# A change to a kernel

A Trainium2 kernel in Tile for eight cores. Each change is traced through the code before it is run; then its result is given, and at the end why.

## The inputs

From the reference program:

~~~python
kernel_name = 'mk_audio_tower_d1_tok_audfeat1024_r4_675259'
~~~

The reference program's inputs, by name, type and shape, before any split over the cores:

~~~text
x: bfloat16 [8, 750, 256]
L0_tok_W: bfloat16 [256, 768]
L0_tok_b: bfloat16 [256]
L0_attn_Wk: bfloat16 [256, 256]
L0_attn_Wq: bfloat16 [256, 256]
L0_attn_Wv: bfloat16 [256, 256]
L0_attn_Wp: bfloat16 [256, 256]
L0_attn_bp: bfloat16 [256]
L0_ffn_w1: bfloat16 [4, 256, 1024]
L0_ffn_b1: bfloat16 [4, 1024]
L0_ffn_w2: bfloat16 [4, 1024, 256]
L0_ffn_b2: bfloat16 [4, 256]
L0_ffn_wr: bfloat16 [256, 4]
L0_ffn_br: bfloat16 [4]
~~~

## The kernel

This version passes the check below.

~~~python
import numpy as np
import ml_dtypes
import concourse.bass as bass
import concourse.tile as tile
from concourse import mybir
from concourse.libnrt import PhysicalAddress, get_dma_mask_from_physical, logical_to_physical_core_id
BF = mybir.dt.bfloat16
F32 = mybir.dt.float32
ACT = mybir.ActivationFunctionType
ALU = mybir.AluOpType
AX = mybir.AxisListType
ENG = mybir.EngineType
T = 744
TS = [128, 128, 128, 128, 128, 104]
Q0 = [0, 384]
QN = [384, 360]
EXP_SET = "natural_log_exp_and_others"
GELU_SET = "gelu_and_others"
def input_shard_spec():
    return {"x": (("core_a", "core_b", "hbm"), None, None)}
def _consts():
    ident = np.eye(128, dtype=np.float32)
    mix = np.zeros((3, 128, 128), np.float32)
    onesp = np.zeros((3, 128, 128), np.float32)
    for k in range(3):
        for a in range(4):
            for b in range(4):
                if a != b:
                    mix[k, 32 * a, 32 * b + k] = 1.0
        for b in range(4):
            onesp[k, 0:4, 32 * b + k] = 1.0
    row0 = np.zeros((128, 128), np.float32)
    row0[0, :] = 1.0
    return np.concatenate([ident, row0, *mix, *onesp], axis=1).astype(ml_dtypes.bfloat16)
def _cf():
    p = np.arange(128)
    even = ((p % 32) < 16).astype(np.float32)
    tri = np.zeros((4, 4), np.float32)
    for e in range(4):
        for j in range(e):
            tri[e, j] = 1.0
    eps = np.full((128, 1), 1e-5, np.float32)
    hm = (p[:, None] // 16 == np.arange(8)[None, :]).astype(np.float32)
    return np.concatenate(
        [even[:, None], 1 - even[:, None], np.tile(tri.reshape(1, 16), (128, 1)), eps, hm], axis=1
    ).astype(np.float32)
def kernel(tc, ins, outs):
    nc = tc.nc
    out = outs[0]
    x = ins["x"]
    V, S, G, PE = nc.vector, nc.scalar, nc.gpsimd, nc.tensor
    cdram = nc.inline_tensor(_consts(), name="kconst_bf")
    cfdram = nc.inline_tensor(_cf(), name="kconst_f")
    with (
        tc.sbuf_pool(name="per", bufs=1) as per,
        tc.sbuf_pool(name="work", bufs=2) as work,
        tc.sbuf_pool(name="pp", bufs=3) as pp,
        tc.psum_pool(name="psS", bufs=2) as psS,
        tc.psum_pool(name="psO", bufs=1) as psO,
        tc.psum_pool(name="psM", bufs=1) as psM,
        tc.psum_pool(name="psF", bufs=2) as psF,
    ):
        cb = per.tile([128, 8, 128], BF, name="cb")
        cf = per.tile([128, 27], F32, name="cf")
        xs = per.tile([128, 6, 256], BF, name="xs")
        tw = per.tile([128, 2, 768], BF, name="tw")
        aw = per.tile([128, 4, 2, 256], BF, name="aw")
        w1 = [per.tile([128, 2, 1024], BF, name=f"w1_{e}") for e in range(4)]
        w2 = [per.tile([128, 8, 256], BF, name=f"w2_{e}") for e in range(4)]
        b1r = per.tile([32, 128], BF, name="b1r")
        b2r = per.tile([4, 256], BF, name="b2r")
        wr = per.tile([128, 2, 4], BF, name="wr")
        bb = per.tile([128, 2, 256], BF, name="bb")
        brb = per.tile([128, 4], BF, name="brb")
        xT = [per.tile([128, 2, 512], BF, name="xTa"), per.tile([128, 2, 384], BF, name="xTb")]
        twT = per.tile([128, 6, 256], BF, name="twT")
        awT = [per.tile([128, 2, 256], BF, name=f"awT{i}") for i in range(4)]
        h = [per.tile([128, 256], F32, name=f"h{i}") for i in range(6)]
        h2 = [per.tile([128, 256], F32, name=f"hr{i}") for i in range(6)]
        lgs = [per.tile([128, 3, 4], F32, name=f"lgs{i}") for i in range(2)]
        sels = [per.tile([128, 3, 4], F32, name=f"sels{i}") for i in range(2)]
        anchor = [per.tile([128, 1], F32, name=f"anc{i}") for i in range(2)]
        hn = [per.tile([128, 3, 256], BF, name=f"hn{i}") for i in range(2)]
        hnT = [per.tile([128, 2, 384], BF, name=f"hnT{i}") for i in range(2)]
        qT = [per.tile([128, 2, 384], BF, name=f"qT{i}") for i in range(2)]
        kT = [per.tile([128, 2, 2, 384], BF, name=f"kT{i}") for i in range(2)]
        v1 = [per.tile([128, 3, 16, 17], BF, name=f"v1_{i}") for i in range(2)]
        b1c = per.tile([128, 32], F32, name="b1c")
        gpad = per.tile([128, 32], BF, name="gpad")
        cg = per.tile([128, 256], BF, name="cg")
        dmat = per.tile([128, 3, 256], BF, name="dmat")
        y = [per.tile([128, 3, 256], BF, name=f"y{i}") for i in range(2)]
        yT = [per.tile([128, 2, 384], BF, name=f"yT{i}") for i in range(2)]
        xnT = [per.tile([128, 2, 384], BF, name=f"xnT{i}") for i in range(2)]
        gt = [per.tile([128, 3, 4], F32, name=f"gt{i}") for i in range(2)]
        gp = [per.tile([128, 4, 32], BF, name=f"gp{i}") for i in range(2)]
        ot = [per.tile([128, 3, 256], BF, name=f"ot{i}") for i in range(2)]
        hT = [[per.tile([128, 8, 384], BF, name=f"hT{e}")] for e in range(4)]
        rcs = [per.tile([128, 2, 3, 8, 1], F32, name=f"rc{i}") for i in range(2)]
        flag = [per.tile([1, 1], mybir.dt.int32, name=f"flag{i}") for i in range(2)]
        every = per.tile([128, 8, 6, 256], BF, name="every")
        warm = per.tile([128, 512], BF, name="warm")
        V.memset(warm[:], 0.0)
        nc.sync.dma_start(xs[:, 0:2, :], x[0, 0:256, :].rearrange("(t p) d -> p t d", p=128))
        nc.scalar.dma_start(cb[:, 0:2, :], cdram[:, 0:256].rearrange("p (k c) -> p k c", c=128))
        nc.sync.dma_start(xs[:, 2:4, :], x[0, 256:512, :].rearrange("(t p) d -> p t d", p=128))
        nc.scalar.dma_start(tw[:], ins["L0_tok_W"][:, :].rearrange("(c p) d -> p c d", p=128))
        for i, n in ((0, "Wq"), (1, "Wk"), (2, "Wv"), (3, "Wp")):
            nc.sync.dma_start(aw[:, i, :, :], ins["L0_attn_" + n][:, :].rearrange("(c p) d -> p c d", p=128))
        V.memset(bb[:], 0.0)
        G.dma_start(cf[:], cfdram[:, :])
        nc.sync.dma_start(bb[0:1, 0, :], ins["L0_tok_b"][:].unsqueeze(0))
        nc.sync.dma_start(xs[:, 4, :], x[0, 512:640, :])
        nc.sync.dma_start(xs[0:110, 5, :], x[0, 640:750, :])
        nc.sync.dma_start(bb[0:1, 1, :], ins["L0_attn_bp"][:].unsqueeze(0))
        nc.sync.dma_start(b1r[:], ins["L0_ffn_b1"][:, :].rearrange("e (m p) -> (e m) p", p=128))
        nc.sync.dma_start(wr[:], ins["L0_ffn_wr"][:, :].rearrange("(c p) e -> p c e", p=128))
        nc.sync.dma_start(brb[:], ins["L0_ffn_br"][:].unsqueeze(0).broadcast_to([128, 4]))
        for e in range(4):
            nc.sync.dma_start(w1[e][:], ins["L0_ffn_w1"][e, :, :].rearrange("(c p) h -> p c h", p=128))
        nc.sync.dma_start(b2r[:], ins["L0_ffn_b2"][:, :])
        nc.sync.dma_start(cb[:, 2:8, :], cdram[:, 256:1024].rearrange("p (k c) -> p k c", c=128))
        for e in range(4):
            nc.sync.dma_start(w2[e][:], ins["L0_ffn_w2"][e, :, :].rearrange("(m p) d -> p m d", p=128))
        ident = cb[:, 0, :]
        row0 = cb[:, 1, :]
        onesc = per.tile([128, 1], BF, name="onesc")
        V.memset(onesc[:], 1.0)
        V.memset(v1[0][:, :, :, 16:17], 1.0)
        V.memset(v1[1][:, :, :, 16:17], 1.0)
        G.memset(cg[:], 0.0)
        G.memset(gp[0][:], 0.0)
        G.memset(gp[1][:], 0.0)
        G.memset(ot[1][:, 2, :], 0.0)
        V.memset(rcs[0][:], 1.0)
        V.memset(rcs[1][:], 1.0)
        man = tc.manual_schedule(engines={ENG.Activation})
        man.__enter__()
        S.preload_act_table_set(EXP_SET)
        def big(dt=F32, n=512):
            return psS.tile([128, 2, n], dt, name="S", tag="S")
        def misc(shape, dt=F32):
            return psM.tile(shape, dt, name="m", tag="m")
        def fbank(shape, dt=F32):
            return psF.tile(shape, dt, name="f", tag="f")
        def xpose_x(g):
            tl = range(0, 4) if g == 0 else range(4, 6)
            p = big(BF, 1024) if g == 0 else misc([128, 2, 256], BF)
            for c in range(2):
                for k, i in enumerate(tl):
                    n = 128 if i < 5 else 110
                    PE.transpose(p[:, c, k * 128:k * 128 + n], xs[0:n, i, c * 128:(c + 1) * 128], ident[0:n, 0:n])
            w = 512 if g == 0 else 238
            if g == 0:
                V.tensor_copy(xT[0][:, 0, :], p[:, 0, 0:w])
                S.copy(xT[0][:, 1, :], p[:, 1, 0:w])
            else:
                V.tensor_copy(xT[1][:, :, 0:128], xT[0][:, :, 384:512])
                V.tensor_copy(xT[1][:, :, 128:128 + w], p[:, :, 0:w])
        def xpose_tw():
            p = big(BF, 1024)
            for o in range(2):
                for k in range(6):
                    PE.transpose(p[:, o, k * 128:(k + 1) * 128], tw[:, o, k * 128:(k + 1) * 128], ident)
            V.tensor_copy(twT[:, :, 0:128], p[:, 0, 0:768].rearrange("p (k o) -> p k o", k=6))
            S.copy(twT[:, :, 128:256], p[:, 1, 0:768].rearrange("p (k o) -> p k o", k=6))
        def xpose_aw(w0, e0, e1):
            p = big(BF, 1024)
            for m in range(2):
                for o in range(2):
                    for c in range(2):
                        PE.transpose(p[:, m, (c * 2 + o) * 128:(c * 2 + o + 1) * 128], aw[:, w0 + m, o, c * 128:(c + 1) * 128], ident)
            for m, e in ((0, e0), (1, e1)):
                dst, src = awT[w0 + m][:].rearrange("p c q -> p (c q)"), p[:, m, 0:512]
                if e == "v":
                    V.tensor_copy(dst, src)
                else:
                    S.copy(dst, src)
        def conv(hf, w):
            st = work.tile([128, 3, 6], F32, name="st")
            mv = work.tile([128, 3, 2], F32, name="mv")
            rs = work.tile([128, 3], F32, name="rs")
            if hf == 1:
                V.memset(mv[:], 1.0)
            for k in range(3):
                n = TS[3 * hf + k]
                hk = h[3 * hf + k]
                p = fbank([128, 256])
                pk = p[0:n, :]
                PE.matmul(pk, row0[:, 0:n], bb[:, 0, :], start=True, stop=False)
                for j in range(3):
                    for c in range(2):
                        t0 = k * 128 + 3 * j
                        PE.matmul(pk, xT[hf][:, c, t0:t0 + n], twT[:, j * 2 + c, :], start=False, stop=(j == 2 and c == 1))
                V.bn_stats(st[0:n, k, :], pk)
                if hf == 0:
                    S.copy(hk[0:n, :], pk)
                else:
                    V.tensor_copy(hk[0:n, :], pk)
                V.bn_aggr(mv[0:n, k, :], st[0:n, k, :])
            S.activation(rs[:], mv[:, :, 1], ACT.Ln, bias=cf[:, 18:19])
            S.activation(rs[:], rs[:], ACT.Exp, scale=-0.5)
            for k in range(3):
                n = TS[3 * hf + k]
                V.tensor_scalar(hn[hf][0:n, k, :], h[3 * hf + k][0:n, :], mv[0:n, k, 0:1], rs[0:n, k:k + 1], op0=ALU.subtract, op1=ALU.mult)
        def xpose(dst, src, hf, psum):
            for c in range(2):
                for k in range(3):
                    n = TS[3 * hf + k]
                    PE.transpose(psum[:, c, k * 128:k * 128 + n], src[0:n, k, c * 128:(c + 1) * 128], ident[0:n, 0:n])
            V.tensor_copy(dst[:, :, 0:QN[hf]], psum[:, :, 0:QN[hf]])
        def qk(hf, hg):
            n = QN[hf]
            for w in range(2):
                p = fbank([128, 384])
                for c in range(2):
                    PE.matmul(p[:, 0:n], awT[w][:, c, hg * 128:(hg + 1) * 128], hnT[hf][:, c, 0:n], start=(c == 0), stop=(c == 1))
                if w == 0:
                    if hf == 0 and hg == 0:
                        S.copy(qT[hf][:, hg, 0:n], p[:, 0:n])
                    else:
                        V.tensor_copy(qT[hf][:, hg, 0:n], p[:, 0:n])
                else:
                    V.tensor_scalar(kT[hf][:, hg, 0, 0:n], p[:, 0:n], cf[:, 0:1], None, op0=ALU.mult)
                    if True:
                        V.tensor_scalar(kT[hf][:, hg, 1, 0:n], p[:, 0:n], cf[:, 1:2], None, op0=ALU.mult)
        def vproj(hf):
            for k in range(3):
                n = TS[3 * hf + k]
                p = fbank([128, 256])
                for c in range(2):
                    PE.matmul(p[0:n, :], hnT[hf][:, c, k * 128:k * 128 + n], awT[2][:, c, :], start=(c == 0), stop=(c == 1))
                V.tensor_copy(v1[hf][0:n, k, :, 0:16], p[0:n, :].rearrange("p (h d) -> p h d", h=16))
        UNITS = [
            [[(0, 0, 384)], [(1, 128, 256), (2, 256, 128)]],
            [[(0, 0, 360)], [(1, 0, 360)], [(2, 0, 360)], [(3, 0, 360)], [(4, 128, 232), (5, 256, 104)]],
        ]
        po_t = {}
        def unit_qk(hf, hg, pr, u):
            par, s0 = pr // 2, 2 * (pr % 2)
            st = big()
            for a in range(2):
                off = 0
                for (kt, qo, n) in UNITS[hf][u]:
                    sp, kn = 32 * (s0 + a), TS[kt]
                    PE.matmul(
                        st[0:kn, a, off:off + n],
                        kT[kt // 3][sp:sp + 32, hg, par, (kt % 3) * 128:(kt % 3) * 128 + kn],
                        qT[hf][sp:sp + 32, hg, qo:qo + n],
                        start=True, stop=True, tile_position=(sp, 0), skip_group_check=True,
                    )
                    off += n
            return st
        def unit_exp(hf, u, st, P):
            off = 0
            for (kt, qo, n) in UNITS[hf][u]:
                kn = TS[kt]
                S.activation(P[0:kn, :, kt, qo:qo + n], st[0:kn, :, off:off + n], ACT.Exp, scale=0.25)
                off += n
                if kt >= 3 * hf:
                    G.affine_select(
                        P[0:kn, :, kt, qo:qo + kn], P[0:kn, :, kt, qo:qo + kn],
                        pattern=[[0, 2], [1, kn]], compare_op=ALU.is_ge, fill=0.0, base=0, channel_multiplier=-1,
                    )
        def av(hf, hg, pr, P, a):
            par, s0 = pr // 2, 2 * (pr % 2)
            if (hf, hg) not in po_t:
                po_t[hf, hg] = psO.tile([128, 3, 136], F32, name="po", tag="po")
            po = po_t[hf, hg]
            hl = 2 * (s0 + a) + par
            for qt in range(3):
                g = hf * 3 + qt
                n = TS[g]
                for kt in range(g + 1):
                    kn = TS[kt]
                    PE.matmul(
                        po[0:n, qt, hl * 17:hl * 17 + 17],
                        P[0:kn, a, kt, qt * 128:qt * 128 + n],
                        v1[kt // 3][0:kn, kt % 3, hg * 8 + hl, :],
                        start=(kt == 0), stop=(kt == g), skip_group_check=True,
                    )
        def norm(hf, hg):
            po = po_t[hf, hg]
            pv = po[:].rearrange("p t (h d) -> p t h d", d=17)
            rc = rcs[hf][:, hg]
            for (a, b, n) in ([(0, 3, 128)] if hf == 0 else [(0, 2, 128), (2, 3, 104)]):
                V.reciprocal(rc[0:n, a:b], pv[0:n, a:b, :, 16:17])
                V.tensor_tensor(
                    y[hf][0:n, a:b, hg * 128:(hg + 1) * 128].rearrange("p t (h d) -> p t h d", d=16),
                    pv[0:n, a:b, :, 0:16], rc[0:n, a:b].broadcast_to([n, b - a, 8, 16]), op=ALU.mult)
        def check(hf):
            r = rcs[hf][:].rearrange("p a b c d -> p (a b c d)")
            mm = work.tile([128, 2], F32, name="mm")
            ok = work.tile([128, 2], F32, name="ok")
            bad = work.tile([128, 1], BF, name="bad")
            V.tensor_reduce(mm[:, 0:1], r, axis=AX.X, op=ALU.max)
            V.tensor_reduce(mm[:, 1:2], r, axis=AX.X, op=ALU.min)
            V.tensor_scalar(ok[:, 0:1], mm[:, 0:1], 1e20, None, op0=ALU.is_le)
            V.tensor_scalar(ok[:, 1:2], mm[:, 1:2], 1e-30, ok[:, 0:1], op0=ALU.is_ge, op1=ALU.mult)
            V.tensor_scalar(bad[:], ok[:, 1:2], -1.0, 1.0, op0=ALU.mult, op1=ALU.add)
            pf = misc([1, 1])
            PE.matmul(pf[:], bad[:], onesc[:], start=True, stop=True)
            V.tensor_copy(flag[hf][:], pf[:])
        def safe_attention(hf):
            wk = [min(384, T - 384 * b) for b in range(hf + 1)]
            with tc.For_i(0, 8, 1) as hl:
                for hg in range(2):
                    qm = work.tile([128, 384], BF, name="qm")
                    V.tensor_scalar(qm[:, 0:QN[hf]], qT[hf][:, hg, 0:QN[hf]], cf[:, bass.ds(hl + 19, 1)], None, op0=ALU.mult)
                    for qt in range(3):
                        g = 3 * hf + qt
                        n = TS[g]
                        st = big()
                        for b in range(hf + 1):
                            w = min(wk[b], 128 * (g + 1) - 384 * b)
                            for par in range(2):
                                PE.matmul(st[0:n, b, 0:w], qm[:, qt * 128:qt * 128 + n], kT[b][:, hg, par, 0:w],
                                          start=(par == 0), stop=(par == 1))
                        nk = min(T, 128 * (g + 1))
                        sc = work.tile([128, 768], F32, name="sc")
                        for b in range(hf + 1):
                            w = min(wk[b], nk - 384 * b)
                            V.tensor_copy(sc[0:n, 384 * b:384 * b + w], st[0:n, b, 0:w])
                        G.affine_select(sc[0:n, 128 * g:128 * g + n], sc[0:n, 128 * g:128 * g + n], pattern=[[-1, n]],
                                        compare_op=ALU.is_ge, fill=-3e38, base=0, channel_multiplier=1)
                        mx = work.tile([128, 1], F32, name="mx")
                        V.tensor_reduce(mx[0:n], sc[0:n, 0:nk], axis=AX.X, op=ALU.max)
                        V.tensor_scalar(sc[0:n, 0:nk], sc[0:n, 0:nk], mx[0:n], None, op0=ALU.subtract)
                        pq = work.tile([128, 768], BF, name="pq")
                        S.activation(pq[0:n, 0:nk], sc[0:n, 0:nk], ACT.Exp, scale=0.25)
                        pt = psS.tile([128, 8, 128], BF, name="S", tag="S")
                        for kt in range(g + 1):
                            kn = TS[kt]
                            PE.transpose(pt[0:kn, kt, 0:n], pq[0:n, 128 * kt:128 * kt + kn], ident[0:n, 0:n])
                        ptb = work.tile([128, 6, 128], BF, name="ptb")
                        if g == 5:
                            V.tensor_copy(ptb[:, 0:5, 0:n], pt[:, 0:5, 0:n])
                            V.tensor_copy(ptb[0:104, 5, 0:n], pt[0:104, 5, 0:n])
                        else:
                            V.tensor_copy(ptb[:, 0:g + 1, 0:n], pt[:, 0:g + 1, 0:n])
                        po = psO.tile([128, 17], F32, name="po", tag="po")
                        for kt in range(g + 1):
                            kn = TS[kt]
                            PE.matmul(po[0:n, :], ptb[0:kn, kt, 0:n], v1[kt // 3][0:kn, kt % 3, bass.ds(hl + 8 * hg, 1), :].rearrange("p h d -> p (h d)"), start=(kt == 0), stop=(kt == g))
                        rq = work.tile([128, 1], F32, name="rq")
                        V.reciprocal(rq[0:n], po[0:n, 16:17])
                        V.tensor_scalar(y[hf][0:n, qt, bass.ds(hl * 16 + 128 * hg, 16)], po[0:n, 0:16], rq[0:n], None, op0=ALU.mult)
        def guard(hf):
            nonlocal man
            man.__exit__(None, None, None)
            rv = nc.values_load(flag[hf][:], min_val=0, max_val=128)
            with tc.If(rv != 0, preferred_fallthrough_block=False):
                safe_attention(hf)
                for c in range(2):
                    y_xpose(hf, c)
                mv, rs = proj(hf)
                xn = ln2(hf, mv, rs)
                xn_xpose(hf, xn)
            man = tc.manual_schedule(engines={ENG.Activation})
            man.__enter__()
            S.copy(anchor[hf][:], xnT[hf][:, 0, 0:1])
        def y_xpose(hf, c):
            pt = misc([128, 384], BF)
            for k in range(3):
                n = TS[3 * hf + k]
                PE.transpose(pt[:, k * 128:k * 128 + n], y[hf][0:n, k, c * 128:(c + 1) * 128], ident[0:n, 0:n])
            V.tensor_copy(yT[hf][:, c, 0:QN[hf]], pt[:, 0:QN[hf]])
        def proj(hf):
            st = work.tile([128, 3, 6], F32, name="st")
            mv = work.tile([128, 3, 2], F32, name="mv")
            rs = work.tile([128, 3], F32, name="rs")
            if hf == 1:
                V.memset(mv[:], 1.0)
            pb = psO.tile([128, 2, 256], F32, name="po", tag="po") if hf == 1 else None
            for k in range(3):
                i = 3 * hf + k
                n = TS[i]
                p = pb[0:n, k, :] if hf == 1 and k < 2 else fbank([128, 256])[0:n, :]
                PE.matmul(p, row0[:, 0:n], bb[:, 1, :], start=True, stop=False, skip_group_check=True)
                for c in range(2):
                    PE.matmul(p, yT[hf][:, c, k * 128:k * 128 + n], awT[3][:, c, :], start=False, stop=(c == 1), skip_group_check=True)
                V.tensor_tensor(h2[i][0:n, :], p, h[i][0:n, :], op=ALU.add)
                V.bn_stats(st[0:n, k, :], h2[i][0:n, :])
                V.bn_aggr(mv[0:n, k, :], st[0:n, k, :])
            return mv, rs
        def ln2(hf, mv, rs):
            S.activation(rs[:], mv[:, :, 1], ACT.Ln, bias=cf[:, 18:19])
            S.activation(rs[:], rs[:], ACT.Exp, scale=-0.5)
            xn = work.tile([128, 3, 256], BF, name="xn")
            for k in range(3):
                i = 3 * hf + k
                n = TS[i]
                V.tensor_scalar(xn[0:n, k, :], h2[i][0:n, :], mv[0:n, k, 0:1], rs[0:n, k:k + 1], op0=ALU.subtract, op1=ALU.mult)
            return xn
        def xn_xpose(hf, xn):
            pt = misc([128, 2, 384], BF)
            xpose(xnT[hf], xn, hf, pt)
        def router(hf):
            lg, sel = lgs[hf], sels[hf]
            if hf == 1:
                V.memset(lg[:], 0.0)
            pl = misc([128, 3, 4])
            for k in range(3):
                n = TS[3 * hf + k]
                for c in range(2):
                    PE.matmul(pl[0:n, k, :], xnT[hf][:, c, k * 128:k * 128 + n], wr[:, c, :], start=(c == 0), stop=(c == 1))
            for (a, b, n) in ([(0, 3, 128)] if hf == 0 else [(0, 2, 128), (2, 3, 104)]):
                V.tensor_tensor(lg[0:n, a:b, :], pl[0:n, a:b, :], brb[0:n].unsqueeze(1).broadcast_to([n, b - a, 4]), op=ALU.add)
            cmp = work.tile([128, 3, 4, 4], F32, name="cmp")
            eq = work.tile([128, 3, 4, 4], F32, name="eq")
            sm = work.tile([128, 3, 1], F32, name="sm")
            sl_ = work.tile([128, 3, 4], F32, name="sl_")
            lj = lg[:].unsqueeze(2).broadcast_to([128, 3, 4, 4])
            le = lg[:].unsqueeze(3).broadcast_to([128, 3, 4, 4])
            tri = cf[:, 2:18].rearrange("p (a b) -> p a b", a=4).unsqueeze(1).broadcast_to([128, 3, 4, 4])
            V.tensor_tensor(cmp[:], lj, le, op=ALU.is_gt)
            V.tensor_tensor(eq[:], lj, le, op=ALU.is_equal)
            V.tensor_tensor(eq[:], eq[:], tri, op=ALU.mult)
            V.tensor_tensor(cmp[:], cmp[:], eq[:], op=ALU.add)
            V.tensor_reduce(sel[:], cmp[:], axis=AX.X, op=ALU.add)
            V.tensor_scalar(sel[:], sel[:], 1.5, None, op0=ALU.is_lt)
            V.tensor_tensor(sl_[:], sel[:], lg[:], op=ALU.mult)
            V.tensor_reduce(sm[:], sl_[:], axis=AX.X, op=ALU.add)
            V.scalar_tensor_tensor(lg[:], lg[:], 2.0, sm[:].broadcast_to([128, 3, 4]), op0=ALU.mult, op1=ALU.subtract)
        def gates(hf):
            sel = sels[hf]
            th = work.tile([128, 3, 4], F32, name="th")
            S.activation(th[:], lgs[hf][:], ACT.Tanh, scale=0.5)
            V.tensor_scalar(th[:], th[:], 0.5, 0.5, op0=ALU.mult, op1=ALU.add)
            V.tensor_tensor(gt[hf][:], th[:], sel[:], op=ALU.mult)
            V.tensor_copy(gp[hf][:, :, 0:3], gt[hf][:].rearrange("p t e -> p e t"))
        def base(hf):
            p = misc([128, 128], BF)
            PE.transpose(p[:], gp[hf][:].rearrange("p a b -> p (a b)"), ident)
            gT = work.tile([128, 128], BF, name="gT")
            V.tensor_copy(gT[:], p[:])
            for k in range(3):
                n = TS[3 * hf + k]
                p2 = misc([128, 256])
                PE.matmul(p2[:], gT[:], dmat[:, k, :], start=True, stop=True)
                V.tensor_tensor(h2[3 * hf + k][0:n, :], p2[0:n, :], h2[3 * hf + k][0:n, :], op=ALU.add)
        def expert_consts():
            pc = misc([128, 256])
            for e in range(4):
                for m in range(8):
                    PE.matmul(pc[32 * e:32 * e + 1, :], gpad[:, e * 8 + m:e * 8 + m + 1], w2[e][:, m, :], start=(m == 0), stop=(m == 7), tile_position=(0, 32 * e))
            for e in range(4):
                V.tensor_copy(cg[32 * e:32 * e + 1, :], pc[32 * e:32 * e + 1, :])
            for k in range(3):
                pd = misc([128, 256])
                PE.matmul(pd[:], cb[:, 2 + k, :], cg[:], start=True, stop=False)
                PE.matmul(pd[:], cb[0:4, 5 + k, :], b2r[:], start=False, stop=True)
                V.tensor_copy(dmat[:, k, :], pd[:])
        def b1prep():
            pb = misc([128, 32], BF)
            PE.transpose(pb[:], b1r[:], ident[0:32, 0:32])
            V.tensor_copy(b1c[:], pb[:])
        def ffn1(hf, e, mp):
            qn = QN[hf]
            p = big()
            for a in range(2):
                m = 2 * mp + a
                for c in range(2):
                    PE.matmul(p[:, a, 0:qn], w1[e][:, c, m * 128:(m + 1) * 128], xnT[hf][:, c, 0:qn], start=(c == 0), stop=(c == 1))
            for a in range(2):
                m = 2 * mp + a
                S.activation(hT[e][0][:, m, 0:qn], p[:, a, 0:qn], ACT.Gelu, bias=b1c[:, e * 8 + m:e * 8 + m + 1])
        def ffn2(hf, e, k, alt=False):
            i = 3 * hf + k
            n = TS[i]
            p = fbank([128, 256])
            for m in range(8):
                PE.matmul(p[0:n, :], hT[e][0][:, m, k * 128:k * 128 + n], w2[e][:, m, :], start=(m == 0), stop=(m == 7))
            o = h2[i][0:n, :] if e < 3 else ot[hf][0:n, k, :]
            V.scalar_tensor_tensor(o, p[0:n, :], gt[hf][0:n, k, e:e + 1], h2[i][0:n, :], op0=ALU.mult, op1=ALU.add)
        pw = fbank([128, 512])
        for _ in range(9):
            PE.matmul(pw[:], warm[:, 0:128], warm[:], start=True, stop=True)
        xpose_x(0)
        xpose_tw()
        xpose_aw(0, "v", "s")
        conv(0, None)
        xpose_aw(2, "s", "s")
        xpose(hnT[0], hn[0], 0, misc([128, 2, 384], BF))
        qk(0, 0)
        fillers = []
        def fill(n=1):
            for _ in range(n):
                if fillers:
                    fillers.pop(0)()
        pend = []
        def flush(n=99):
            for _ in range(n):
                if pend:
                    pend.pop(0)()
        def attn_block(hf, hg, d, nfill):
            prs = (2 * d, 2 * d + 1)
            nkt = 3 * hf + 3
            nu = len(UNITS[hf])
            Ps = [pp.tile([128, 2, nkt, 384], BF, name="P", tag="P") for _ in prs]
            for u in range(nu):
                sts = [unit_qk(hf, hg, pr, u) for pr in prs]
                for st, P in zip(sts, Ps):
                    unit_exp(hf, u, st, P)
                flush(-(-len(pend) // (nu - u)))
                fill(nfill)
            for pr, P in zip(prs, Ps):
                for a in range(2):
                    pend.append(lambda hf=hf, hg=hg, pr=pr, P=P, a=a: av(hf, hg, pr, P, a))
            if d == 1:
                pend.append(lambda hf=hf, hg=hg: norm(hf, hg))
        fillers += [lambda: (vproj(0), qk(0, 1)), lambda: (xpose_x(1), conv(1, None)),
                    lambda: (xpose(hnT[1], hn[1], 1, misc([128, 2, 384], BF)), qk(1, 0)),
                    lambda: vproj(1), lambda: (qk(1, 1), b1prep())]
        for hg in range(2):
            for d in range(2):
                attn_block(0, hg, d, 1)
        pend += [lambda: y_xpose(0, 1), lambda: check(0)]
        fill(99)
        y_xpose(0, 0)
        st = {}
        def f_proj(hf):
            st["mv"] = proj(hf)
        def f_ln2(hf):
            st["xn"] = ln2(hf, *st["mv"])
            xn_xpose(hf, st["xn"])
        fillers += [lambda: None, lambda: None, lambda: None, lambda: f_proj(0), lambda: None, lambda: f_ln2(0)]
        attn_block(1, 0, 0, 1)
        attn_block(1, 0, 1, 1)
        fill(99)
        guard(0)
        S.preload_act_table_set(GELU_SET)
        S.activation(gpad[:], b1c[:], ACT.Gelu)
        for mp in range(4):
            ffn1(0, 0, mp)
        router(0)
        gates(0)
        for e in range(1, 3):
            for mp in range(4):
                ffn1(0, e, mp)
            if e == 1:
                expert_consts()
                base(0)
        S.preload_act_table_set(EXP_SET)
        fillers += [lambda e=e, k=k: ffn2(0, e, k) for e in range(3) for k in range(3)]
        attn_block(1, 1, 0, 1)
        y_xpose(1, 0)
        attn_block(1, 1, 1, 1)
        flush()
        y_xpose(1, 1)
        check(1)
        f_proj(1)
        S.preload_act_table_set(GELU_SET)
        for mp in range(4):
            ffn1(0, 3, mp)
        fill(99)
        S.preload_act_table_set(EXP_SET)
        f_ln2(1)
        for k in range(3):
            ffn2(0, 3, k)
        guard(1)
        S.preload_act_table_set(GELU_SET)
        for mp in range(4):
            ffn1(1, 0, mp)
        router(1)
        gates(1)
        base(1)
        for e in range(1, 4):
            for mp in range(4):
                ffn1(1, e, mp)
                if mp < 3:
                    ffn2(1, e - 1, mp)
        for k in range(3):
            ffn2(1, 3, k)
        man.__exit__(None, None, None)
        parts = [(0, 0, 3), (1, 0, 1), (1, 1, 2), (1, 2, 3)]
        def root_of(arm):
            base = arm.logical - arm.logical % 8
            return logical_to_physical_core_id(base, arm.node_id_4, trn_type="TRN2")
        with tc.collective(replica_groups=[list(range(8))], shared_outs=[every[:]], sems=len(parts)) as cc:
            for arm in tc.SwitchCoreId([ENG.Pool, ENG.SP], n=512):
                rank = arm.logical % 8
                dst = root_of(arm)
                if rank != 0:
                    pa = PhysicalAddress.from_phys(dst, node_id=arm.node_id_4)
                    mask = get_dma_mask_from_physical(arm.pa.phys, dst)
                    for i, (hf, a, b) in enumerate(parts):
                        cc.remote_dma(
                            every[:, rank, 3 * hf + a:3 * hf + b, :].rearrange("p t d -> p (t d)"),
                            ot[hf][:, a:b, :].rearrange("p t d -> p (t d)"),
                            remote_sem=cc.sems[i], pid=pa.pnc, routing_id=pa.rid, dma_engine_mask=mask)
                else:
                    cc.wait_entry_barrier(synchronizes=[every[:]])
                    total = sum(
                        get_dma_mask_from_physical(
                            logical_to_physical_core_id(arm.logical + r, arm.node_id_4, trn_type="TRN2"), dst).bit_count()
                        for r in range(1, 8))
                    for i, (hf, a, b) in enumerate(parts):
                        for t in range(a, b):
                            g = 3 * hf + t
                            n = TS[g]
                            nc.sync.dma_start(out[0, g * 128:g * 128 + n, :], ot[hf][0:n, t, :])
                        cc.wait_inc(cc.sems[i], total, acquire=[every[:, 1:8, 3 * hf + a:3 * hf + b, :]])
                        for t in range(a, b):
                            g = 3 * hf + t
                            n = TS[g]
                            nc.sync.dma_start(out[1:8, g * 128:g * 128 + n, :].rearrange("r p d -> p r d"), every[0:n, 1:8, g, :])
~~~

## The check

Each version is built for the chip and then run in the instruction-level simulator with its race detector on. The run must end, and the outputs must be finite and agree with the reference within bounds. A version can fail by a data race, a semaphore race, a deadlock, NaN or inf, wrong values, a read of memory that it has not written, or a refusal by the build. The simulator fills memory that was never written with NaN and refuses most reads of bytes that still belong to an earlier tile. Tile gives a tile its slot at its first write; tiles of one tag take their slots in the order in which the code first writes them, while other ready work may be reordered; a deadlock over slots is found when the kernel is built.

## Change 1, to the kernel above

~~~diff
--- before.py
+++ after.py
@@ -176,28 +176,31 @@
                     V.tensor_copy(dst, src)
                 else:
                     S.copy(dst, src)
-        def conv(hf, w):
-            st = work.tile([128, 3, 6], F32, name="st")
-            mv = work.tile([128, 3, 2], F32, name="mv")
+        lnw = {}
+        def conv_tile(hf, k):
+            if k == 0:
+                lnw[hf] = (work.tile([128, 3, 6], F32, name="st"), work.tile([128, 3, 2], F32, name="mv"))
+                if hf == 1:
+                    V.memset(lnw[hf][1][:], 1.0)
+            st, mv = lnw[hf]
+            n = TS[3 * hf + k]
+            hk = h[3 * hf + k]
+            p = fbank([128, 256])
+            pk = p[0:n, :]
+            PE.matmul(pk, row0[:, 0:n], bb[:, 0, :], start=True, stop=False)
+            for j in range(3):
+                for c in range(2):
+                    t0 = k * 128 + 3 * j
+                    PE.matmul(pk, xT[hf][:, c, t0:t0 + n], twT[:, j * 2 + c, :], start=False, stop=(j == 2 and c == 1))
+            V.bn_stats(st[0:n, k, :], pk)
+            if hf == 0:
+                S.copy(hk[0:n, :], pk)
+            else:
+                V.tensor_copy(hk[0:n, :], pk)
+            V.bn_aggr(mv[0:n, k, :], st[0:n, k, :])
+        def ln1(hf):
+            mv = lnw[hf][1]
             rs = work.tile([128, 3], F32, name="rs")
-            if hf == 1:
-                V.memset(mv[:], 1.0)
-            for k in range(3):
-                n = TS[3 * hf + k]
-                hk = h[3 * hf + k]
-                p = fbank([128, 256])
-                pk = p[0:n, :]
-                PE.matmul(pk, row0[:, 0:n], bb[:, 0, :], start=True, stop=False)
-                for j in range(3):
-                    for c in range(2):
-                        t0 = k * 128 + 3 * j
-                        PE.matmul(pk, xT[hf][:, c, t0:t0 + n], twT[:, j * 2 + c, :], start=False, stop=(j == 2 and c == 1))
-                V.bn_stats(st[0:n, k, :], pk)
-                if hf == 0:
-                    S.copy(hk[0:n, :], pk)
-                else:
-                    V.tensor_copy(hk[0:n, :], pk)
-                V.bn_aggr(mv[0:n, k, :], st[0:n, k, :])
             S.activation(rs[:], mv[:, :, 1], ACT.Ln, bias=cf[:, 18:19])
             S.activation(rs[:], rs[:], ACT.Exp, scale=-0.5)
             for k in range(3):
@@ -220,10 +223,14 @@
                         S.copy(qT[hf][:, hg, 0:n], p[:, 0:n])
                     else:
                         V.tensor_copy(qT[hf][:, hg, 0:n], p[:, 0:n])
+                elif hf == 0 and hg == 0:
+                    for par in range(2):
+                        V.tensor_scalar(kT[hf][:, hg, par, 0:n], p[:, 0:n], cf[:, par:par + 1], None, op0=ALU.mult)
                 else:
-                    V.tensor_scalar(kT[hf][:, hg, 0, 0:n], p[:, 0:n], cf[:, 0:1], None, op0=ALU.mult)
-                    if True:
-                        V.tensor_scalar(kT[hf][:, hg, 1, 0:n], p[:, 0:n], cf[:, 1:2], None, op0=ALU.mult)
+                    kk = work.tile([128, 384], BF, name="kk")
+                    V.tensor_copy(kk[:, 0:n], p[:, 0:n])
+                    for par in range(2):
+                        G.tensor_scalar(kT[hf][:, hg, par, 0:n], kk[:, 0:n], cf[:, par:par + 1], None, op0=ALU.mult)
         def vproj(hf):
             for k in range(3):
                 n = TS[3 * hf + k]
@@ -338,7 +345,7 @@
                             V.tensor_copy(ptb[0:104, 5, 0:n], pt[0:104, 5, 0:n])
                         else:
                             V.tensor_copy(ptb[:, 0:g + 1, 0:n], pt[:, 0:g + 1, 0:n])
-                        po = psO.tile([128, 17], F32, name="po", tag="po")
+                        po = misc([128, 17])
                         for kt in range(g + 1):
                             kn = TS[kt]
                             PE.matmul(po[0:n, :], ptb[0:kn, kt, 0:n], v1[kt // 3][0:kn, kt % 3, bass.ds(hl + 8 * hg, 1), :].rearrange("p h d -> p (h d)"), start=(kt == 0), stop=(kt == g))
@@ -479,7 +486,9 @@
         xpose_x(0)
         xpose_tw()
         xpose_aw(0, "v", "s")
-        conv(0, None)
+        for k in range(3):
+            conv_tile(0, k)
+        ln1(0)
         xpose_aw(2, "s", "s")
         xpose(hnT[0], hn[0], 0, misc([128, 2, 384], BF))
         qk(0, 0)
@@ -494,6 +503,9 @@
                 if pend:
                     pend.pop(0)()
         def attn_block(hf, hg, d, nfill):
+            for _ in attn_units(hf, hg, d, nfill):
+                pass
+        def attn_units(hf, hg, d, nfill):
             prs = (2 * d, 2 * d + 1)
             nkt = 3 * hf + 3
             nu = len(UNITS[hf])
@@ -502,16 +514,17 @@
                 sts = [unit_qk(hf, hg, pr, u) for pr in prs]
                 for st, P in zip(sts, Ps):
                     unit_exp(hf, u, st, P)
-                flush(-(-len(pend) // (nu - u)))
+                flush(-(-len(pend) // max(1, nu - u - (2 if nu > 2 else 0))))
                 fill(nfill)
+                yield u
             for pr, P in zip(prs, Ps):
                 for a in range(2):
                     pend.append(lambda hf=hf, hg=hg, pr=pr, P=P, a=a: av(hf, hg, pr, P, a))
             if d == 1:
                 pend.append(lambda hf=hf, hg=hg: norm(hf, hg))
-        fillers += [lambda: (vproj(0), qk(0, 1)), lambda: (xpose_x(1), conv(1, None)),
-                    lambda: (xpose(hnT[1], hn[1], 1, misc([128, 2, 384], BF)), qk(1, 0)),
-                    lambda: vproj(1), lambda: (qk(1, 1), b1prep())]
+        fillers += [lambda: vproj(0), lambda: (qk(0, 1), xpose_x(1)), lambda: conv_tile(1, 0), lambda: conv_tile(1, 1),
+                    lambda: conv_tile(1, 2), lambda: (ln1(1), xpose(hnT[1], hn[1], 1, misc([128, 2, 384], BF))),
+                    lambda: qk(1, 0), lambda: vproj(1)]
         for hg in range(2):
             for d in range(2):
                 attn_block(0, hg, d, 1)
@@ -524,10 +537,11 @@
         def f_ln2(hf):
             st["xn"] = ln2(hf, *st["mv"])
             xn_xpose(hf, st["xn"])
-        fillers += [lambda: None, lambda: None, lambda: None, lambda: f_proj(0), lambda: None, lambda: f_ln2(0)]
+        fillers += [lambda: qk(1, 1), lambda: b1prep(), lambda: f_proj(0), lambda: None, lambda: None, lambda: f_ln2(0)]
         attn_block(1, 0, 0, 1)
-        attn_block(1, 0, 1, 1)
-        fill(99)
+        rest = attn_units(1, 0, 1, 1)
+        for _ in range(3):
+            next(rest)
         guard(0)
         S.preload_act_table_set(GELU_SET)
         S.activation(gpad[:], b1c[:], ACT.Gelu)
@@ -542,6 +556,8 @@
                 expert_consts()
                 base(0)
         S.preload_act_table_set(EXP_SET)
+        for _ in rest:
+            pass
         fillers += [lambda e=e, k=k: ffn2(0, e, k) for e in range(3) for k in range(3)]
         attn_block(1, 1, 0, 1)
         y_xpose(1, 0)
~~~

### Trace

1. Hunks in order.
 - `conv` splits into `conv_tile(hf, k)` and `ln1(hf)`; `lnw` carries work tiles `st` and `mv`.
 - `qk` gains a work tile `kk` and two `G.tensor_scalar` writes into `kT`, except for (0,0).
 - The safe-path `po` moves from psO tag `po` to psM tag `m`.
 - The first `conv(0, None)` becomes three tiles plus `ln1(0)`.
 - `attn_block` drains a generator `attn_units`; the flush divisor changes.
 - The first filler list has 8 entries and the second 6.
 - `rest` runs three units of block (1,0,1) before `guard(0)` and two after the Gelu work.

2. Are `st` and `mv` still the right tiles when `ln1(1)` runs? Tags `st` and `mv` have 2 slots. Half 0 takes the first, half 1 the second, and the next user is `proj(0)`, coded after `ln1(1)`. The tuple is made at k=0, and `V.memset(lnw[hf][1][:], 1.0)` is there, so rows 104..127 of tile 2 are written before `mv[:, :, 1]` is read over 128 rows. For k=2 the last column read is 256+6+104=366, and `xT[1]` is filled to 128+238=366. No stray read.

3. Is the new `qk` path legal and equal? `kk[:, 0:n]` is copied by VectorE out of PSUM, so GpSimd reads only SBUF: `kk` and `cf`. That respects the Trainium skill's PSUM rule that GpSimd has no access. Values are p rounded to bf16, then times 1 or 0; the old form rounded p times 1 or 0. They are identical. `kk` has 2 slots and three uses, each released by two Pool operations that wait on nothing later. Space grows by 2×768 bytes; the persistent tiles sum to about 155 KB, work to about 19 KB and P to 27.6 KB, so about 203 KB against roughly 213 KB usable. The addition leaves well over 5 KiB.

4. First filler list by hand. Four half-0 blocks have two units each and `nfill` is 1, giving eight fills:
 - block (0,0,0): `vproj(0)`, then `qk(0,1)` with `xpose_x(1)`;
 - block (0,0,1): `conv_tile(1,0)`, `conv_tile(1,1)`;
 - block (0,1,0): `conv_tile(1,2)`, then `ln1(1)` with the transpose;
 - block (0,1,1): `qk(1,0)`, `vproj(1)`.
 The first `av` is flushed in block (0,0,1), after `vproj(0)`. Block (0,1,0) reads `kT[0]` head group 1, written in fill 2. Block (1,0,0) reads `kT[1]` group 0, written in fill 7. Every producer precedes its reader.

5. Could `ln1(1)` on the fixed ScalarE order close a cycle? Its Ln waits on `bn_aggr`, which waits on conv matmuls, which need `xT[1]` and a psF slot. psF slots are released by VectorE in half 1. None of that needs a later ScalarE instruction, so the order holds.

6. Flush counts. For nu=5 the divisors are 3, 2, 1, 1, 1. Entering (1,0,0), `pend` holds four `av`, `norm(0,1)`, `y_xpose(0,1)` and `check(0)`: 7 entries.
 - u=0 pops 3, fills `qk(1,1)`.
 - u=1 pops 2 (`av`, `norm`), fills `b1prep`.
 - u=2 pops 2 (`y_xpose`, `check`), then fills `f_proj(0)`.
 - u=3 and u=4 fill the two empty lambdas.
 So `proj(0)` comes after both halves of `yT[0]`; `y_xpose(0,0)` ran before the block. With empty `pend` the count is -(-0//1)=0, harmless.

7. Block (1,0,1), first part. `pend` is four `av` of d=0. u=0 pops 2 and fills `f_ln2(0)`; u=1 pops 1; u=2 pops 1. Fillers are then empty, so dropping `fill(99)` loses nothing. At `guard(0)`, `flag[0]`, `h2`, `xnT[0]` and `b1c` have all been produced in code order.

8. P slots: tag `P` has 3. Name the group-0 half-1 tiles P0..P3. P3's first exp needs P0's slot, while `av` of P0 is coded just after. Only ScalarE is under manual order, and those `av` matmuls depend on finished exps with their `affine_select`, on `v1` and on `po`, whose former holder is released by `norm(0,1)`. TensorE can run them first. At the guard P2 and P3 hold slots with units 0..2 written, and nothing in the branch asks for tag `P`.

9. What does the branch allocate while `po(1,0)` is live? It was first written in step 7 and is released only by `norm(1,0)`, which now cannot move ahead because units 3 and 4 follow the `S.copy(anchor...)` on ScalarE. A psO request in the branch would wait for ever. `safe_attention` now says `po = misc([128, 17])`, and `proj(0)` takes `pb` only `if hf == 1`. So psO is not requested in `guard(0)`.

10. Does `misc` stand free in the branch? It has one slot. The last earlier holders are `b1prep`, `y_xpose(0,1)`, `check(0)` and the `xn` transpose, each released by a VectorE copy. Inside the loop, `po` is released by the reciprocal and the scaling; no other `misc` tile is open, since `pt` there is from psS. The later `y_xpose` follows it. The score tiles in psS are all consumed by exps of units 0..2 before the branch. Banks stay 4+1+1+2=8.

11. The remainder. `for _ in rest` resumes at u=3: keys of tile 3, then tiles 4 and 5. It runs after `S.preload_act_table_set(EXP_SET)`, so Exp is in its set. `pend` and the fillers are empty there. The generator then appends four `av` and `norm(1,0)`. Block (1,1,0) pops 2, 2, 1, so `norm(1,0)` precedes `y_xpose(1,0)`. All columns of P2 and P3 that `av` reads are written by units 0..4 as listed in `UNITS`. P5's slot comes from P2, whose `av` needs only those finished units.

12. `po(1,1)` first appears in block (1,1,1), after `norm(1,0)`. `f_proj(1)` asks for psO after `flush()`, and `guard(1)` again after that holder's bn work. Nine `ffn2` fillers meet ten fills before `ffn1(0,3)`; `hT` for experts 0..2 is ready. No stale buffer shows up.

13. `gpad` reads `b1c` after the guard, with `b1prep` at u=1 of (1,0,0). Names: `rest`, `lnw` and `kk` are defined before use, no caller of `conv` is left, and `st` inside the generator is local.

14. Weighing: no fault was found. The riskiest piece is holding `po(1,0)` and two half-written P tiles across the conditional; it is closed by `po = misc([128, 17])` and by `pb` being taken only for half 1. The remaining doubt is builder behaviour over slots at the branch. The forecast is a pass.

Verdict before the run: it passes the check (chance of passing: 85 in 100).

### Result

The version passed the check.

## Why change 1 passed

A near version deadlocked:

~~~text
concourse.bass_interp.DeadlockException: Deadlock detected!
Tile po_922 (needed by I-890, BassTileConditionalBlock from kernel.py::359) is waiting for a slot of tag 'po' (without tag= or offset=, a tile's tag is its name) of pool 'psO' (bufs=1); all of that tag's slots are held by po_799.
If the tiles on a line above must be live at the same time, raise bufs= for their tag or give some of them another tag.
Core 0, ins I-1101, InstTensorCopy from kernel.py::368 deadlocked waiting for instruction I-1098, InstTensorCopy from kernel.py::214 to complete in instruction I-1101
[cut]
~~~

From that version to this one:

~~~diff
--- before.py
+++ after.py
@@ -346,5 +346,5 @@
                         else:
                             V.tensor_copy(ptb[:, 0:g + 1, 0:n], pt[:, 0:g + 1, 0:n])
-                        po = psO.tile([128, 17], F32, name="po", tag="po")
+                        po = misc([128, 17])
                         for kt in range(g + 1):
                             kn = TS[kt]
@@ -515,5 +515,5 @@
                 for st, P in zip(sts, Ps):
                     unit_exp(hf, u, st, P)
-                flush(-(-len(pend) // (nu - u)))
+                flush(-(-len(pend) // max(1, nu - u - (2 if nu > 2 else 0))))
                 fill(nfill)
                 yield u
~~~

The weakest place is `guard(0)`, now entered with block (1,0,1) stopped after three units. The four `av` calls popped there have already written `po_t[1, 0]`, which holds psO's only slot. Its last reader, `norm(1, 0)`, is appended only when `rest` is drained after the Gelu work. Units 3 and 4 follow `S.copy(anchor...)` in the manual ScalarE order, and that copy reads `xnT[0]`, which the branch writes, so nothing can free that slot before the branch.

The line that keeps this right is `po = misc([128, 17])` in `safe_attention`. `proj(0)` asks for no psO tile either: `pb` is taken only `if hf == 1`.

The near version had `psO.tile([128, 17], F32, name="po", tag="po")` there. Its message says that po_922, needed by a conditional block, waits while po_799 holds all of tag `po` with `bufs=1`. The tile numbers are not mapped to lines, but po_799 is very likely `po_t[1, 0]`, since `norm(0, 1)` frees the earlier holder. Tile found this while building, so nothing reached a chip.

Tag `m` can serve instead: inside the loop no other `misc` tile is open, and each earlier holder ends in a VectorE copy.

The rule comes from the message: a conditional block cannot start while a live tile that is not used inside it holds the only slot of a tag that it asks for, and `bufs=1` allows one live tile per tag.

The trace in hindsight. Step 9 decided it, naming the held `po(1,0)`, the late `norm(1,0)` and the moved request; the near version's message confirms its "would wait for ever".

Step 2 has one false count: "the last column read is 256+6+104=366". 366 is the exclusive end of the slice; the last column is 365, so the conclusion stands.

The other recounts hold: pops 3, 2, 2 and then 2, 1, 1; ten fills for nine fillers; eight banks; about 203 KB of SBUF. Step 6 also closes a real risk: `check(0)` and `y_xpose(0, 1)` leave `pend` before `f_proj(0)` at u=2.

The pass settles step 14's doubt about slots at the branch, for the checker only.

To carry over. When a change moves a conditional into the middle of a block, list each tile live across it with the instruction that releases it, then check that nothing inside the branch asks for a slot of the same single-buffer tag.
